# A change to a kernel

A Trainium2 kernel in Tile for eight cores. Each change is traced through the code before it is run; then its result is given, and at the end why.

## The inputs

From the reference program:

~~~python
kernel_name = 'mk_sandwich_d1_jaxref_r8_1c7572'
~~~

The reference program's inputs, by name, type and shape, before any split over the cores:

~~~text
L0_attn_hidden_states: bfloat16 [2, 1024, 128]
L0_attn_W_basis: bfloat16 [64, 128]
L0_attn_W_v: bfloat16 [128, 128]
L0_attn_b_v: bfloat16 [128]
L0_attn_W_o: bfloat16 [128, 128]
L0_attn_b_o: bfloat16 [128]
L0_ffn_gate_w: bfloat16 [64, 128]
L0_ffn_gate_bias: bfloat16 [64]
L0_ffn_Wg: bfloat16 [64, 88, 128]
L0_ffn_Wu: bfloat16 [64, 88, 128]
L0_ffn_Wd: bfloat16 [64, 128, 88]
L0_ffn_Sg: bfloat16 [176, 128]
L0_ffn_Su: bfloat16 [176, 128]
L0_ffn_Sd: bfloat16 [128, 176]
~~~

## The kernel

This version passes the check below.

~~~python
import concourse.bass as bass
from concourse import mybir
BF = mybir.dt.bfloat16
F32 = mybir.dt.float32
ACT = mybir.ActivationFunctionType
ALU = mybir.AluOpType
AX = mybir.AxisListType
NEG = -1.0e30
EPS = 1e-5
EVAC = {1, 3, 5, 8, 10, 12, 14, 16, 18}
POOL_SU = {1, 3, 5}
POOL_R = {0, 2, 4, 6, 8, 10, 12, 14, 16, 18}
def input_shard_spec():
    return {"L0_attn_hidden_states": ("core_a", None, None)}
def kernel(tc, ins, outs):
    with tc.manual_schedule():
        _body(tc, tc.nc, ins, outs[0])
def _body(tc, nc, ins, out):
    x_d = ins["L0_attn_hidden_states"][0].rearrange("(f p n) c -> p f n c", f=2, p=128)
    wg_d = ins["L0_ffn_Wg"][:, :, :].rearrange("e i h -> (e i) h")
    wu_d = ins["L0_ffn_Wu"][:, :, :].rearrange("e i h -> (e i) h")
    wd_d = ins["L0_ffn_Wd"][:, :, :]
    with (
        tc.sbuf_pool(name="const", bufs=1) as cp,
        tc.sbuf_pool(name="work", bufs=1) as wp,
        tc.sbuf_pool(name="ffn", bufs=8) as fp,
        tc.psum_pool(name="ps", bufs=1) as ps,
    ):
        def bank(k, dt=F32, name="b"):
            return ps.tile([128, 512 if dt == F32 else 1024], dt, tag=f"b{k}", name=f"{name}_{k}")
        def wt(shape, dt, name):
            return wp.tile(shape, dt, name=name)
        def ct(shape, dt, name):
            return cp.tile(shape, dt, name=name)
        x_sb = ct([128, 2, 4, 128], BF, "x_sb")
        wb = ct([64, 128], BF, "wb")
        wo = ct([128, 128], BF, "wo")
        wv = ct([128, 128], BF, "wv")
        bv = ct([128, 1], BF, "bv")
        bo = ct([1, 128], BF, "bo")
        gw = ct([64, 128], BF, "gw")
        gb = ct([1, 64], BF, "gb")
        sd = ct([128, 176], BF, "sd")
        wgT = ct([128, 5632], BF, "wgT")
        wuT = ct([128, 5632], BF, "wuT")
        wd = ct([128, 128, 44], BF, "wd")
        sgT = ct([128, 176], BF, "sgT")
        suT = ct([128, 176], BF, "suT")
        zt = ct([128, 256], BF, "zt")
        nc.gpsimd.memset(zt[:], 0.0)
        nc.sync.dma_start(out=x_sb[:, 0], in_=x_d[:, 0])
        nc.scalar.dma_start(out=x_sb[:, 1], in_=x_d[:, 1])
        nc.sync.dma_start(out=wb[:], in_=ins["L0_attn_W_basis"][:, :])
        nc.sync.dma_start(out=wo[:], in_=ins["L0_attn_W_o"][:, :])
        nc.gpsimd.dma_start(out=wv[:], in_=ins["L0_attn_W_v"][:, :])
        nc.gpsimd.dma_start(out=bv[:], in_=ins["L0_attn_b_v"][:].rearrange("(p o) -> p o", o=1))
        nc.gpsimd.dma_start(out=bo[:], in_=ins["L0_attn_b_o"][:].rearrange("(o p) -> o p", o=1))
        nc.sync.dma_start_transpose(out=wgT[:], in_=wg_d)
        nc.sync.dma_start(out=gw[:], in_=ins["L0_ffn_gate_w"][:, :])
        nc.sync.dma_start(out=gb[:], in_=ins["L0_ffn_gate_bias"][:].rearrange("(o p) -> o p", o=1))
        nc.sync.dma_start_transpose(out=wuT[:], in_=wu_d)
        nc.sync.dma_start(out=wd[0:128:2], in_=wd_d[:, :, 0:44])
        nc.sync.dma_start(out=wd[1:128:2], in_=wd_d[:, :, 44:88])
        nc.sync.dma_start(out=sd[:], in_=ins["L0_ffn_Sd"][:, :])
        nc.sync.dma_start_transpose(out=sgT[:], in_=ins["L0_ffn_Sg"][:, :])
        nc.sync.dma_start_transpose(out=suT[:], in_=ins["L0_ffn_Su"][:, :])
        j_ve = nc.vector.snap(nc.vector.partition_id() % 4)
        epst = ct([128, 1], F32, "epst")
        nc.vector.memset(epst[:], EPS)
        ones = ct([128, 128], BF, "ones")
        nc.vector.memset(ones[:], 1.0)
        halft = ct([128, 1], F32, "halft")
        nc.vector.memset(halft[:], 0.5)
        ones1 = ct([1, 128], BF, "ones1")
        nc.vector.memset(ones1[:], 1.0)
        vaug = ct([128, 8, 129], BF, "vaug")
        nc.vector.memset(vaug[:, :, 128:129], 1.0)
        scr = ct([128, 1], F32, "scr")
        nc.scalar.activation(scr[:], epst[:], ACT.Sqrt)
        m_ac = nc.scalar.snap((3 - nc.scalar.partition_id() % 4) * 128)
        ident = ct([128, 128], BF, "ident")
        nc.gpsimd.affine_select(
            out=ident[:], in_=ones[:], pattern=[[-1, 128]], compare_op=ALU.is_equal, fill=0.0,
            base=0, channel_multiplier=1,
        )
        ident32 = ct([128, 128], F32, "ident32")
        wq = ct([128, 7, 128], BF, "wq")
        wk = ct([128, 7, 128], BF, "wk")
        for t, sgn in ((wq, 1), (wk, -1)):
            for a, b, base in ((0, 4, 0), (4, 7, -1)):
                nc.gpsimd.affine_select(
                    out=t[:, a:b, :], in_=zt[:, 0:128].unsqueeze(1).to_broadcast([128, b - a, 128]),
                    pattern=[[0, b - a], [-sgn, 128]], compare_op=ALU.is_ge, fill=NEG,
                    base=base, channel_multiplier=sgn,
                )
        wq_f = wq[:].rearrange("p n q -> p (n q)")
        wk_f = wk[:].rearrange("p n q -> p (n q)")
        mq = ct([128, 512], BF, "mq")
        mk_ = ct([128, 512], BF, "mk")
        pws = [bank(0)]
        def spin(k, n=256):
            for _ in range(k):
                nc.tensor.matmul(pws[0][:, 0:n], lhsT=zt[:, 0:128], rhs=zt[:, 0:n], start=True, stop=True)
        spin(15)
        pA = bank(1)
        nc.tensor.matmul(pA[:, 0:128], lhsT=wb[:], rhs=wb[:], start=True, stop=True)
        pT = bank(2, BF)
        nc.tensor.transpose(pT[:, 0:128], wo[:], ident[:])
        A_sb = ct([128, 128], BF, "A_sb")
        woT = ct([128, 128], BF, "woT")
        spin(4)
        xn = ct([128, 8, 128], BF, "xn")
        xnT = ct([128, 8, 128], BF, "xnT")
        xqT = ct([128, 256], BF, "xqT")
        xnT_flat = xnT[:].rearrange("p b q -> p (b q)")
        st = [wt([128, 4, 6], F32, f"st{f}") for f in range(2)]
        mv = [wt([128, 4, 2], F32, f"mv{f}") for f in range(2)]
        sdv = [wt([128, 4], F32, f"sdv{f}") for f in range(2)]
        rs = [wt([128, 4], F32, f"rs{f}") for f in range(2)]
        nmr = [wt([128, 4], F32, f"nmr{f}") for f in range(2)]
        def stats(f, n):
            nc.vector.bn_stats(st[f][:, n, :], x_sb[:, f, n, :])
        def aggr(f, n):
            nc.vector.bn_aggr(mv[f][:, n, :], st[f][:, n, :])
        def root(f):
            nc.scalar.activation(sdv[f][:], mv[f][:, :, 1], ACT.Sqrt, bias=epst[:])
        def recip(f):
            nc.vector.reciprocal(rs[f][:], sdv[f][:])
        def negmean(f):
            nc.vector.scalar_tensor_tensor(nmr[f][:], mv[f][:, :, 0], -1.0, rs[f][:], ALU.mult, ALU.mult)
        def norm(f, n, eng):
            o, i = xn[:, f * 4 + n, :], x_sb[:, f, n, :]
            if eng is nc.scalar:
                nc.scalar.activation(o, i, ACT.Identity, scale=rs[f][:, n : n + 1], bias=nmr[f][:, n : n + 1])
            else:
                eng.tensor_scalar(o, i, mv[f][:, n, 0:1], rs[f][:, n : n + 1], ALU.subtract, ALU.mult)
        def turn(f, px):
            for n in range(4):
                nc.tensor.transpose(px[:, n * 128 : (n + 1) * 128], xn[:, f * 4 + n, :], ident[:])
        dst0 = xnT[:, 0:4, :].rearrange("p b c -> p (b c)")
        dst1 = xnT[:, 4:8, :].rearrange("p b c -> p (b c)")
        qT = wt([128, 256], BF, "qT")
        M_sb = ct([128, 128], BF, "M_sb")
        bbc = ct([128, 128], F32, "bbc")
        for n in range(4):
            stats(0, n)
        for n in range(4):
            aggr(0, n)
        root(0)
        stats(1, 0)
        recip(0)
        stats(1, 1)
        negmean(0)
        norm(0, 1, nc.vector)
        norm(0, 2, nc.vector)
        stats(1, 2)
        stats(1, 3)
        nc.scalar.copy(mq[:], wq_f[:, bass.ds(m_ac, 512)])
        norm(0, 0, nc.scalar)
        norm(0, 3, nc.gpsimd)
        nc.scalar.copy(woT[:], pT[:, 0:128])
        nc.scalar.copy(A_sb[:], pA[:, 0:128])
        pM = bank(4)
        nc.tensor.matmul(pM[:, 0:128], lhsT=wv[:], rhs=woT[:], start=True, stop=True)
        px0 = bank(5, BF)
        turn(0, px0)
        pSA = bank(6)
        nc.tensor.matmul(pSA[:], lhsT=ident[:], rhs=mq[:], start=True, stop=False, skip_group_check=True)
        for n in range(4):
            aggr(1, n)
        root(1)
        nc.scalar.copy(M_sb[:], pM[:, 0:128])
        nc.vector.tensor_copy(xqT[:, 0:128], px0[:, bass.ds(j_ve * 128, 128)])
        nc.scalar.copy(dst0[:], px0[:, 0:512])
        pQA = bank(3)
        nc.tensor.matmul(pQA[:, 0:128], lhsT=A_sb[:], rhs=xqT[:, 0:128], start=True, stop=True)
        recip(1)
        norm(1, 3, nc.gpsimd)
        negmean(1)
        norm(1, 1, nc.vector)
        norm(1, 2, nc.vector)
        nc.gpsimd.tensor_copy(ident32[:], ident[:])
        nc.scalar.copy(qT[:, 0:128], pQA[:, 0:128])
        norm(1, 0, nc.scalar)
        spin(3)
        def scores_t(k, grp):
            f = 0 if grp < 2 else 1
            qh = 0 if grp == 0 else 1
            pS = bank(k)
            if grp != 1:
                nc.tensor.matmul(
                    pS[:], lhsT=ident[:], rhs=mk_[:], start=True, stop=False, skip_group_check=True
                )
            for n in range(4):
                nc.tensor.matmul(
                    pS[:, n * 128 : (n + 1) * 128], lhsT=xnT[:, f * 4 + n, :], rhs=qT[:, qh * 128 : (qh + 1) * 128],
                    start=(grp == 1 and n == 0), stop=False, skip_group_check=True,
                )
            return pS
        def probs(grp, pS):
            qh = 0 if grp == 0 else 1
            nc.tensor.matmul(
                pS[:].rearrange("p (n q) -> p n q", n=4),
                lhsT=negm[:, qh : qh + 1].to_broadcast([128, 128]),
                rhs=ident[:].unsqueeze(1).to_broadcast([128, 4, 128]),
                start=False, stop=True, skip_group_check=True,
            )
        def expo(grp, pS):
            pe = wt([128, 4, 128], BF, f"pe{grp}")
            nc.scalar.activation(pe[:].rearrange("p n q -> p (n q)"), pS[:], ACT.Exp, scale=0.125)
            return pe
        def vproj(f, pV):
            for n in range(4):
                nc.tensor.matmul(
                    pV[:, n * 128 : (n + 1) * 128], lhsT=xnT[:, f * 4 + n, :], rhs=M_sb[:],
                    start=(n == 0), stop=(n == 3), skip_group_check=True,
                )
        def values(f, pV):
            nc.vector.tensor_tensor(
                vaug[:, f * 4 : f * 4 + 4, 0:128], pV[:].rearrange("p (n c) -> p n c", n=4),
                bbc[:].unsqueeze(1).to_broadcast([128, 4, 128]), ALU.add,
            )
        negm = wt([128, 2], BF, "negm")
        nc.tensor.matmul(pSA[:], lhsT=qT[:, 0:128], rhs=xnT_flat[:, 0:512], start=False, stop=True, skip_group_check=True)
        pV0 = bank(5)
        vproj(0, pV0)
        px1 = bank(1, BF)
        turn(1, px1)
        nc.vector.tensor_reduce(negm[:, 0:1], pSA[:], AX.X, ALU.max, negate=True)
        nc.vector.tensor_copy(xqT[:, 128:256], px1[:, bass.ds(j_ve * 128, 128)])
        nc.vector.tensor_copy(dst1[:], px1[:, 0:512])
        nc.scalar.copy(mk_[:], wk_f[:, bass.ds(m_ac, 512)])
        pB = bank(2)
        nc.tensor.matmul(pB[:, 0:128], lhsT=bv[:].to_broadcast([128, 128]), rhs=woT[:], start=True, stop=False)
        pSB1 = bank(3)
        nc.tensor.matmul(pSB1[:], lhsT=ident[:], rhs=mq[:], start=True, stop=False, skip_group_check=True)
        pQB = bank(7)
        nc.tensor.matmul(pQB[:, 0:128], lhsT=A_sb[:], rhs=xqT[:, 128:256], start=True, stop=True)
        nc.vector.tensor_copy(qT[:, 128:256], pQB[:, 0:128])
        nc.tensor.matmul(pB[:, 0:128], lhsT=ones1[:], rhs=bo[:], start=False, stop=True)
        nc.scalar.copy(bbc[:], pB[:, 0:128])
        nc.scalar.activation(scr[:], epst[:], ACT.Exp)
        pSB0 = bank(0)
        nc.tensor.matmul(pSB0[:], lhsT=qT[:, 128:256], rhs=xnT_flat[:, 0:512], start=True, stop=True)
        nc.tensor.matmul(pSB1[:], lhsT=qT[:, 128:256], rhs=xnT_flat[:, 512:1024], start=False, stop=True, skip_group_check=True)
        mB = wt([128, 2], F32, "mB")
        nc.vector.tensor_reduce(mB[:, 0:1], pSB0[:], AX.X, ALU.max)
        nc.vector.tensor_reduce(mB[:, 1:2], pSB1[:], AX.X, ALU.max)
        nc.vector.tensor_reduce(negm[:, 1:2], mB[:], AX.X, ALU.max, negate=True)
        pS0 = scores_t(4, 0)
        probs(0, pS0)
        pe0 = expo(0, pS0)
        values(0, pV0)
        pS1 = scores_t(2, 1)
        pS2 = scores_t(1, 2)
        pV1 = bank(6)
        vproj(1, pV1)
        values(1, pV1)
        def attend(pO, srcs, k, total):
            for pe, base in srcs:
                for n in range(4):
                    nc.tensor.matmul(
                        pO[:, 0:129], lhsT=pe[:, n, :], rhs=vaug[:, base + n, :],
                        start=(k == 0), stop=(k == total - 1),
                    )
                    k += 1
        pO = [None, None]
        probs(1, pS1)
        probs(2, pS2)
        pO[0] = bank(5, name="pO")
        attend(pO[0], [(pe0, 0)], 0, 4)
        pe1 = expo(1, pS1)
        pe2 = expo(2, pS2)
        nc.scalar.activation(scr[:], epst[:], ACT.Sqrt)
        pO[1] = bank(6, name="pO")
        attend(pO[1], [(pe1, 0)], 0, 8)
        attend(pO[1], [(pe2, 4)], 4, 8)
        SE = float(EPS ** 0.5)
        hT = ct([128, 256], BF, "hT")
        hTl = ct([128, 256], BF, "hTl")
        x1 = [wt([128, 128], F32, f"x1{b}") for b in range(2)]
        hh = [wt([128, 128], BF, f"hh{b}") for b in range(2)]
        hl = [wt([128, 128], BF, f"hl{b}") for b in range(2)]
        h32 = [wt([128, 128], F32, f"h32{b}") for b in range(2)]
        w = [wt([128, 128], F32, f"w{b}") for b in range(2)]
        cols = {}
        def col(name, b, n=1):
            if (name, b) not in cols:
                cols[name, b] = wt([128, n], F32, f"{name}{b}")
            return cols[name, b]
        xqs = [x_sb[:, b, bass.ds(j_ve, 1), :].rearrange("p o c -> p (o c)") for b in range(2)]
        def ln_a(b):
            nc.vector.tensor_scalar(col("es", b)[:], pO[b][:, 128:129], SE, 0.0, ALU.mult, ALU.add)
            nc.vector.bn_stats(col("st1", b, 6)[:], pO[b][:, 0:128])
            nc.gpsimd.tensor_tensor(col("e1", b)[:], col("es", b)[:], col("es", b)[:], ALU.mult)
            nc.vector.bn_aggr(col("mv1", b, 2)[:], col("st1", b, 6)[:])
            if b == 0:
                nc.gpsimd.tensor_tensor(col("ve1", b)[:], col("mv1", b, 2)[:, 1:2], col("e1", b)[:], ALU.add)
                nc.gpsimd.tensor_tensor(col("sd1", b)[:], col("ve1", b)[:], halft[:], ALU.pow)
            else:
                nc.scalar.activation(col("sd1", b)[:], col("mv1", b, 2)[:, 1:2], ACT.Sqrt, bias=col("e1", b)[:])
        def ln_e(b):
            if b == 1:
                nc.gpsimd.tensor_tensor(col("ve1", b)[:], col("mv1", b, 2)[:, 1:2], col("e1", b)[:], ALU.add)
            nc.gpsimd.tensor_tensor(col("e2", b)[:], col("ve1", b)[:], epst[:], ALU.mult)
        def ln_w(b):
            nc.vector.scalar_tensor_tensor(w[b][:], xqs[b], col("sd1", b)[:], pO[b][:, 0:128], ALU.mult, ALU.add)
        def ln_s(b):
            nc.vector.bn_stats(col("st2", b, 6)[:], w[b][:])
        def ln_g(b):
            nc.vector.bn_aggr(col("mv2", b, 2)[:], col("st2", b, 6)[:])
            nc.scalar.activation(col("sd2", b)[:], col("mv2", b, 2)[:, 1:2], ACT.Sqrt, bias=col("e2", b)[:])
        def ln_r(b):
            nc.vector.reciprocal(col("r2", b)[:], col("sd2", b)[:])
        def ln_h(b):
            nc.vector.tensor_scalar(
                hh[b][:], w[b][:], col("mv2", b, 2)[:, 0:1], col("r2", b)[:], ALU.subtract, ALU.mult
            )
        def resid(b):
            nc.gpsimd.tensor_scalar(
                x1[b][:], w[b][:], col("mv1", b, 2)[:, 0:1], col("r1", b)[:], ALU.subtract, ALU.mult
            )
        def route(b):
            V = nc.vector
            th, sc, sf = col("th", b, 64), col("sc", b, 64), col("sf", b, 64)
            m1, sf2, m2 = col("m1", b, 8), col("sf2", b, 64), col("m2", b, 8)
            gs, t8, gm, mk = col("gs", b, 8), col("t8", b, 8), col("gm", b, 8), col("mk", b, 64)
            v8, mr, wsel, ws = col("v8", b, 8), col("mr", b, 64), col("wsel", b, 64), col("ws", b)
            yield V.scalar_tensor_tensor(sf[:], th[:], 0.5, gbias[:], ALU.mult, ALU.add)
            nc.gpsimd.tensor_scalar(sc[:], th[:], 0.5, 0.5, ALU.mult, ALU.add)
            yield V.tensor_reduce(m1[:], sf[:].rearrange("p (g e) -> p g e", g=8), AX.X, ALU.max)
            yield V.match_replace(sf2[:], m1[:], sf[:], NEG)
            yield V.tensor_reduce(m2[:], sf2[:].rearrange("p (g e) -> p g e", g=8), AX.X, ALU.max)
            yield V.tensor_tensor(gs[:], m1[:], m2[:], ALU.add)
            yield V.max(t8[:], gs[:])
            yield V.tensor_scalar(gm[:], gs[:], t8[:, 3:4], None, ALU.is_ge)
            yield V.tensor_tensor(
                mk[:].rearrange("p (g e) -> p g e", g=8), sf[:].rearrange("p (g e) -> p g e", g=8),
                gm[:].unsqueeze(2).to_broadcast([128, 8, 8]), ALU.mult,
            )
            yield V.max(v8[:], mk[:])
            yield V.match_replace(mr[:], v8[:], mk[:], NEG)
            yield V.scalar_tensor_tensor(wsel[:], mr[:], 0.5 * NEG, sc[:], ALU.is_le, ALU.mult, accum_out=ws[:])
            yield V.tensor_scalar(ws[:], ws[:], 1e-20, None, ALU.add)
            yield V.reciprocal(ws[:], ws[:])
            rw = wt([128, 64, 2], BF, f"rw{b}")
            cols["rw", b] = rw
            yield V.tensor_scalar(
                rw[:], wsel[:].unsqueeze(2).to_broadcast([128, 64, 2]), ws[:], 2.5, ALU.mult, ALU.mult
            )
        def step(g, n=1):
            for _ in range(n):
                next(g, None)
        gbias = ct([128, 64], F32, "gbias")
        gwc = ct([64, 128], F32, "gwc")
        gwT = ct([128, 64], F32, "gwT")
        gst = wt([64, 6], F32, "gst")
        gmv = wt([64, 2], F32, "gmv")
        nc.vector.bn_stats(gst[:], gw[:])
        nc.vector.bn_aggr(gmv[:], gst[:])
        nc.vector.tensor_scalar(gwc[:], gw[:], gmv[:, 0:1], 0.5, ALU.subtract, ALU.mult)
        ln_a(0)
        ln_a(1)
        ln_e(0)
        ln_e(1)
        pG = bank(4)
        nc.tensor.matmul(pG[:, 0:64], lhsT=ones1[:], rhs=gb[:], start=True, stop=True)
        pT2 = bank(7)
        nc.tensor.transpose(pT2[:, 0:64], gwc[:], ident32[0:64, 0:64])
        nc.scalar.activation(gbias[:], pG[:, 0:64], ACT.Identity, bias=halft[:])
        nc.scalar.copy(gwT[:], pT2[:, 0:64])
        pW = bank(0)
        wT = ct([128, 256], F32, "wT")
        for b in range(2):
            ln_w(b)
            nc.tensor.transpose(pW[:, b * 128 : (b + 1) * 128], w[b][:], ident32[:])
        ln_s(0)
        ln_s(1)
        ln_g(0)
        ln_g(1)
        nc.scalar.copy(wT[:], pW[:, 0:256])
        pL = bank(1)
        for b in range(2):
            nc.tensor.matmul(
                pL[:, b * 64 : (b + 1) * 64], lhsT=wT[:, b * 128 : (b + 1) * 128], rhs=gwT[:], start=True, stop=True
            )
        for b in range(2):
            nc.vector.reciprocal(col("r1", b)[:], col("sd1", b)[:])
        nc.scalar.activation(scr[:], epst[:], ACT.Silu)
        ln_r(0)
        ln_r(1)
        ln_h(0)
        ln_h(1)
        for b in range(2):
            nc.scalar.activation(col("th", b, 64)[:], pL[:, b * 64 : (b + 1) * 64], ACT.Tanh, scale=col("r2", b)[:])
        resid(0)
        resid(1)
        pH = bank(2, BF, "pH")
        for b in range(2):
            nc.tensor.transpose(pH[:, b * 128 : (b + 1) * 128], hh[b][:], ident[:])
        nc.vector.tensor_copy(hT[:], pH[:, 0:256])
        ring = [0]
        def nxt():
            k = ring[0] % 6
            ring[0] += 1
            return k
        def gate_up(u):
            pg = bank(nxt(), name="pg")
            pu = bank(nxt(), name="pu")
            rows = (128, 128) if u < 22 else (128, 48)
            for pp, wT, sT in ((pg, wgT, sgT), (pu, wuT, suT)):
                for ci in range(2):
                    lhsT = (
                        wT[:, 2 * u + ci : 5632 : 44] if u < 22 else sT[:, ci * 128 : ci * 128 + rows[ci]]
                    )
                    nc.tensor.matmul(
                        pp[0 : rows[ci], ci * 256 : (ci + 1) * 256], lhsT=lhsT, rhs=hT[:], start=True, stop=True
                    )
            s = fp.tile([128, 512], BF, name="s")
            h0 = wt([128, 512], BF, f"h0_{u}")
            if u == 22:
                todo[u] = []
                for ci in range(2):
                    r = rows[ci]
                    sl = slice(ci * 256, (ci + 1) * 256)
                    nc.scalar.activation(s[0:r, sl], pg[0:r, sl], ACT.Silu)
                    todo[u].append((nc.vector, h0[0:r, sl], s[0:r, sl], pu[0:r, sl]))
                return h0
            nc.scalar.activation(s[:], pg[:], ACT.Silu)
            if u in EVAC:
                ub = fp.tile([128, 512], BF, name="ub")
                nc.scalar.copy(ub[:], pu[:])
                todo[u] = [(nc.gpsimd if u in POOL_SU else nc.vector, h0[:], s[:], ub[:])]
            else:
                todo[u] = [(nc.vector, h0[:], s[:], pu[:])]
            return h0
        todo = {}
        def mult(u):
            for eng, o, a, b in todo.pop(u):
                eng.tensor_tensor(o, a, b, ALU.mult)
        hids = {}
        def weigh(u):
            if u == 22:
                hids[u] = h0s[u]
                return
            hids[u] = wt([128, 512], BF, f"hid_{u}")
            eng = nc.gpsimd if u in POOL_R else nc.vector
            eng.tensor_tensor(hids[u][:], h0s[u][:], R2f, ALU.mult)
        h0s = {}
        r0 = route(0)
        r1 = route(1)
        def steps(n):
            for _ in range(n):
                step(r0)
                step(r1)
        ring[0] = 3
        h0s[0] = gate_up(0)
        steps(4)
        mult(0)
        h0s[1] = gate_up(1)
        mult(1)
        h0s[2] = gate_up(2)
        steps(4)
        mult(2)
        h0s[3] = gate_up(3)
        mult(3)
        steps(3)
        h0s[4] = gate_up(4)
        mult(4)
        h0s[5] = gate_up(5)
        mult(5)
        steps(9)
        h0s[6] = gate_up(6)
        mult(6)
        PRE = 7
        pR = bank(7)
        for b in range(2):
            nc.tensor.matmul(
                pR[:, b * 128 : (b + 1) * 128], lhsT=cols["rw", b][:].rearrange("p e f -> p (e f)"), rhs=ident[:],
                start=True, stop=True,
            )
        R2 = ct([128, 2, 256], BF, "R2")
        nc.scalar.copy(R2[:], pR[:, 0:256].unsqueeze(1).to_broadcast([128, 2, 256]))
        R2f = R2[:].rearrange("p a t -> p (a t)")
        order = [u for u in range(PRE, 15)] + [22] + [u for u in range(15, 22)]
        full = list(range(PRE)) + order
        po = []
        sdT = ct([128, 2, 128], BF, "sdT")
        def down(u, blks=(0, 1)):
            for blk in blks:
                for ci in range(2):
                    r = 128 if u < 22 or ci == 0 else 48
                    wap = wd[:, :, 2 * u + ci] if u < 22 else sdT[0:r, ci, :]
                    nc.tensor.matmul(
                        po[blk][:, 0:128],
                        lhsT=hids[u][0:r, ci * 256 + blk * 128 : ci * 256 + (blk + 1) * 128],
                        rhs=wap, start=(u == full[0] and ci == 0), stop=(u == full[-1] and ci == 1),
                    )
        nd = 0
        nw = 0
        for i, u in enumerate(order):
            if u == 12:
                pT3 = bank(nxt(), BF)
                nc.tensor.transpose(pT3[:, 0:128], sd[:, 0:128], ident[:])
                nc.tensor.transpose(pT3[0:48, 128:256], sd[:, 128:176], ident[:])
                nc.scalar.copy(sdT[:, 0, :], pT3[:, 0:128])
                nc.scalar.copy(sdT[0:48, 1, :], pT3[0:48, 128:256])
            h0s[u] = gate_up(u)
            mult(u)
            for _ in range(2):
                if nw < PRE + i:
                    weigh(full[nw])
                    nw += 1
            if i >= 3:
                if not po:
                    po.extend([bank(6, name="po"), bank(7, name="po")])
                k = 0
                while nd < nw - 2 and k < 2:
                    down(full[nd])
                    nd += 1
                    k += 1
        while nw < 23:
            weigh(full[nw])
            nw += 1
        for u in full[nd:21]:
            down(u)
        for blk in range(2):
            for u in full[21:]:
                down(u, (blk,))
        ov = out[:, :, :].rearrange("b (f p n) c -> p f b (n c)", f=2, p=128)
        nc.scalar.activation(scr[:], epst[:], ACT.Sqrt)
        pbs = [po[b][:, 0:128] for b in range(2)]
        y = [col("y", b, 128) for b in range(2)]
        mine = [ct([128, 128], BF, f"mine{b}") for b in range(2)]
        every = [ct([128, 8, 128], BF, f"every{b}") for b in range(2)]
        for b in range(2):
            nc.vector.bn_stats(col("stf", b, 6)[:], pbs[b])
            nc.vector.bn_aggr(col("mvf", b, 2)[:], col("stf", b, 6)[:])
            nc.scalar.activation(col("sdf", b)[:], col("mvf", b, 2)[:, 1:2], ACT.Sqrt, bias=epst[:])
            nc.vector.tensor_scalar(y[b][:], pbs[b], col("mvf", b, 2)[:, 0:1], None, ALU.subtract)
            nc.vector.reciprocal(col("rf", b)[:], col("sdf", b)[:])
            nc.vector.scalar_tensor_tensor(mine[b][:], y[b][:], col("rf", b)[:], x1[b][:], ALU.mult, ALU.add)
        with tc.collective(replica_groups=[list(range(8))], shared_outs=[every[0][:], every[1][:]], sems=2) as cc:
            for b in range(2):
                cc.remote_dma_broadcast_einops(every[b][:], mine[b][:], remote_sem=cc.sems[b], repeat="R p c -> S p R c")
            for b in range(2):
                cc.wait_inc(cc.sems[b], 16, acquire=[every[b][:]])
        for b in range(2):
            eng = nc.sync if b == 0 else nc.scalar
            eng.dma_start(out=ov[:, b], in_=every[b][:].rearrange("p (b n) c -> p b (n c)", b=2))
~~~

## The check

Each version is built for the chip and then run in the instruction-level simulator with its race detector on. The run must end, and the outputs must be finite and agree with the reference within bounds. A version can fail by a data race, a semaphore race, a deadlock, NaN or inf, wrong values, a read of memory that it has not written, or a refusal by the build. The simulator fills memory that was never written with NaN and refuses most reads of bytes that still belong to an earlier tile. Tile gives a tile its slot at its first write; tiles of one tag take their slots in the order in which the code first writes them, while other ready work may be reordered; a deadlock over slots is found when the kernel is built. The race detector takes semaphore waits and drains, with what follows from them, as order. Queue order serves between TensorE's matmuls and transposes, except in the row-tile case below; on another engine it does not order a compute instruction's write after an earlier compute instruction's read, whatever the distance. It also counts as data races, when nothing orders them, two engines on one PSUM bank and 32-partition quadrant, reads included; two matmuls from different row tiles of one tiling mode into one bank and quadrant; and two Pool instructions in which different Q7 cores both read or both write the same 16 partitions, the cores being counted from each operand's start partition. A wait on an engine's compute instruction covers its earlier compute instructions. Most reads of SBUF or PSUM bytes last written under another tensor's name are refused, padding included.

## Change 1, to the kernel above

~~~diff
--- before.py
+++ after.py
@@ -50,11 +50,11 @@
         nc.gpsimd.memset(zt[:], 0.0)
         nc.sync.dma_start(out=x_sb[:, 0], in_=x_d[:, 0])
         nc.scalar.dma_start(out=x_sb[:, 1], in_=x_d[:, 1])
+        nc.scalar.dma_start(out=bo[:], in_=ins["L0_attn_b_o"][:].rearrange("(o p) -> o p", o=1))
         nc.sync.dma_start(out=wb[:], in_=ins["L0_attn_W_basis"][:, :])
         nc.sync.dma_start(out=wo[:], in_=ins["L0_attn_W_o"][:, :])
         nc.gpsimd.dma_start(out=wv[:], in_=ins["L0_attn_W_v"][:, :])
         nc.gpsimd.dma_start(out=bv[:], in_=ins["L0_attn_b_v"][:].rearrange("(p o) -> p o", o=1))
-        nc.gpsimd.dma_start(out=bo[:], in_=ins["L0_attn_b_o"][:].rearrange("(o p) -> o p", o=1))
         nc.sync.dma_start_transpose(out=wgT[:], in_=wg_d)
         nc.sync.dma_start(out=gw[:], in_=ins["L0_ffn_gate_w"][:, :])
         nc.sync.dma_start(out=gb[:], in_=ins["L0_ffn_gate_bias"][:].rearrange("(o p) -> o p", o=1))
@@ -71,13 +71,15 @@
         nc.vector.memset(ones[:], 1.0)
         halft = ct([128, 1], F32, "halft")
         nc.vector.memset(halft[:], 0.5)
+        mhalf = ct([128, 1], F32, "mhalf")
+        nc.vector.memset(mhalf[:], -0.5)
         ones1 = ct([1, 128], BF, "ones1")
         nc.vector.memset(ones1[:], 1.0)
         vaug = ct([128, 8, 129], BF, "vaug")
         nc.vector.memset(vaug[:, :, 128:129], 1.0)
         scr = ct([128, 1], F32, "scr")
         nc.scalar.activation(scr[:], epst[:], ACT.Sqrt)
-        m_ac = nc.scalar.snap((3 - nc.scalar.partition_id() % 4) * 128)
+        m_pe = nc.tensor.snap((3 - nc.tensor.partition_id() % 4) * 128)
         ident = ct([128, 128], BF, "ident")
         nc.gpsimd.affine_select(
             out=ident[:], in_=ones[:], pattern=[[-1, 128]], compare_op=ALU.is_equal, fill=0.0,
@@ -86,22 +88,23 @@
         ident32 = ct([128, 128], F32, "ident32")
         wq = ct([128, 7, 128], BF, "wq")
         wk = ct([128, 7, 128], BF, "wk")
-        for t, sgn in ((wq, 1), (wk, -1)):
-            for a, b, base in ((0, 4, 0), (4, 7, -1)):
-                nc.gpsimd.affine_select(
-                    out=t[:, a:b, :], in_=zt[:, 0:128].unsqueeze(1).to_broadcast([128, b - a, 128]),
-                    pattern=[[0, b - a], [-sgn, 128]], compare_op=ALU.is_ge, fill=NEG,
-                    base=base, channel_multiplier=sgn,
-                )
-        wq_f = wq[:].rearrange("p n q -> p (n q)")
-        wk_f = wk[:].rearrange("p n q -> p (n q)")
-        mq = ct([128, 512], BF, "mq")
-        mk_ = ct([128, 512], BF, "mk")
-        pws = [bank(0)]
+        def triangle(t, sgn, part):
+            a, b, base = ((0, 4, 0), (4, 7, -1))[part]
+            nc.gpsimd.affine_select(
+                out=t[:, a:b, :], in_=zt[:, 0:128].unsqueeze(1).to_broadcast([128, b - a, 128]),
+                pattern=[[0, b - a], [-sgn, 128]], compare_op=ALU.is_ge, fill=NEG,
+                base=base, channel_multiplier=sgn,
+            )
+        triangle(wq, 1, 0)
+        triangle(wq, 1, 1)
+        triangle(wk, -1, 0)
+        mq = wq[:].rearrange("p n q -> p (n q)")[:, bass.ds(m_pe, 512)]
+        mk_ = wk[:].rearrange("p n q -> p (n q)")[:, bass.ds(m_pe, 512)]
+        pws = [bank(3)]
         def spin(k, n=256):
             for _ in range(k):
                 nc.tensor.matmul(pws[0][:, 0:n], lhsT=zt[:, 0:128], rhs=zt[:, 0:n], start=True, stop=True)
-        spin(15)
+        spin(14)
         pA = bank(1)
         nc.tensor.matmul(pA[:, 0:128], lhsT=wb[:], rhs=wb[:], start=True, stop=True)
         pT = bank(2, BF)
@@ -134,69 +137,85 @@
                 nc.scalar.activation(o, i, ACT.Identity, scale=rs[f][:, n : n + 1], bias=nmr[f][:, n : n + 1])
             else:
                 eng.tensor_scalar(o, i, mv[f][:, n, 0:1], rs[f][:, n : n + 1], ALU.subtract, ALU.mult)
-        def turn(f, px):
-            for n in range(4):
+        def turn(f, px, tiles):
+            for n in tiles:
                 nc.tensor.transpose(px[:, n * 128 : (n + 1) * 128], xn[:, f * 4 + n, :], ident[:])
         dst0 = xnT[:, 0:4, :].rearrange("p b c -> p (b c)")
         dst1 = xnT[:, 4:8, :].rearrange("p b c -> p (b c)")
         qT = wt([128, 256], BF, "qT")
         M_sb = ct([128, 128], BF, "M_sb")
         bbc = ct([128, 128], F32, "bbc")
+        brow = ct([1, 128], BF, "brow")
         for n in range(4):
             stats(0, n)
         for n in range(4):
             aggr(0, n)
         root(0)
         stats(1, 0)
+        stats(1, 1)
         recip(0)
-        stats(1, 1)
+        norm(0, 3, nc.gpsimd)
+        stats(1, 2)
         negmean(0)
-        norm(0, 1, nc.vector)
-        norm(0, 2, nc.vector)
-        stats(1, 2)
         stats(1, 3)
-        nc.scalar.copy(mq[:], wq_f[:, bass.ds(m_ac, 512)])
+        nc.scalar.copy(A_sb[:], pA[:, 0:128])
+        nc.scalar.copy(woT[:], pT[:, 0:128])
         norm(0, 0, nc.scalar)
-        norm(0, 3, nc.gpsimd)
-        nc.scalar.copy(woT[:], pT[:, 0:128])
-        nc.scalar.copy(A_sb[:], pA[:, 0:128])
         pM = bank(4)
         nc.tensor.matmul(pM[:, 0:128], lhsT=wv[:], rhs=woT[:], start=True, stop=True)
-        px0 = bank(5, BF)
-        turn(0, px0)
-        pSA = bank(6)
-        nc.tensor.matmul(pSA[:], lhsT=ident[:], rhs=mq[:], start=True, stop=False, skip_group_check=True)
+        pB = bank(2)
+        nc.tensor.matmul(pB[:, 0:128], lhsT=bv[:].to_broadcast([128, 128]), rhs=woT[:], start=True, stop=False)
+        nc.tensor.matmul(pB[:, 0:128], lhsT=ones1[:], rhs=bo[:], start=False, stop=True)
+        spin(2)
         for n in range(4):
             aggr(1, n)
         root(1)
         nc.scalar.copy(M_sb[:], pM[:, 0:128])
-        nc.vector.tensor_copy(xqT[:, 0:128], px0[:, bass.ds(j_ve * 128, 128)])
-        nc.scalar.copy(dst0[:], px0[:, 0:512])
-        pQA = bank(3)
-        nc.tensor.matmul(pQA[:, 0:128], lhsT=A_sb[:], rhs=xqT[:, 0:128], start=True, stop=True)
+        nc.scalar.copy(brow[:], pB[0:1, 0:128])
+        nc.scalar.copy(bbc[:], pB[:, 0:128])
+        norm(0, 1, nc.vector)
+        norm(0, 2, nc.vector)
+        triangle(wk, -1, 1)
+        px0 = bank(5, BF)
+        turn(0, px0, (0, 3, 1, 2))
+        pSA = bank(6)
+        nc.tensor.matmul(pSA[:], lhsT=ident[:], rhs=mq, start=True, stop=False, skip_group_check=True)
+        pSB1 = bank(3)
+        nc.tensor.matmul(pSB1[:], lhsT=ident[:], rhs=mq, start=True, stop=False, skip_group_check=True)
         recip(1)
         norm(1, 3, nc.gpsimd)
-        negmean(1)
-        norm(1, 1, nc.vector)
-        norm(1, 2, nc.vector)
         nc.gpsimd.tensor_copy(ident32[:], ident[:])
+        for n in range(3):
+            norm(1, n, nc.vector)
+        nc.scalar.copy(dst0[:], px0[:, 0:512])
+        nc.vector.tensor_copy(xqT[:, 0:128], px0[:, bass.ds(j_ve * 128, 128)])
+        px1 = bank(1, BF)
+        turn(1, px1, range(4))
+        pQA = bank(4)
+        nc.tensor.matmul(pQA[:, 0:128], lhsT=A_sb[:], rhs=xqT[:, 0:128], start=True, stop=True)
+        nc.vector.tensor_copy(xqT[:, 128:256], px1[:, bass.ds(j_ve * 128, 128)])
         nc.scalar.copy(qT[:, 0:128], pQA[:, 0:128])
-        norm(1, 0, nc.scalar)
-        spin(3)
-        def scores_t(k, grp):
+        nc.scalar.copy(dst1[:], px1[:, 0:512])
+        nc.scalar.activation(scr[:], epst[:], ACT.Exp)
+        pV0 = bank(2)
+        nc.tensor.matmul(
+            pV0[:].rearrange("p (n c) -> p n c", n=4), lhsT=ones1[:],
+            rhs=brow[:].unsqueeze(1).to_broadcast([1, 4, 128]), start=True, stop=False, skip_group_check=True,
+        )
+        pQB = bank(7)
+        nc.tensor.matmul(pQB[:, 0:128], lhsT=A_sb[:], rhs=xqT[:, 128:256], start=True, stop=True)
+        nc.vector.tensor_copy(qT[:, 128:256], pQB[:, 0:128])
+        nc.tensor.matmul(pSA[:], lhsT=qT[:, 0:128], rhs=xnT_flat[:, 0:512], start=False, stop=True, skip_group_check=True)
+        def keymask(pS):
+            nc.tensor.matmul(pS[:], lhsT=ident[:], rhs=mk_, start=True, stop=False, skip_group_check=True)
+        def scores_t(pS, grp):
             f = 0 if grp < 2 else 1
             qh = 0 if grp == 0 else 1
-            pS = bank(k)
-            if grp != 1:
-                nc.tensor.matmul(
-                    pS[:], lhsT=ident[:], rhs=mk_[:], start=True, stop=False, skip_group_check=True
-                )
             for n in range(4):
                 nc.tensor.matmul(
                     pS[:, n * 128 : (n + 1) * 128], lhsT=xnT[:, f * 4 + n, :], rhs=qT[:, qh * 128 : (qh + 1) * 128],
                     start=(grp == 1 and n == 0), stop=False, skip_group_check=True,
                 )
-            return pS
         def probs(grp, pS):
             qh = 0 if grp == 0 else 1
             nc.tensor.matmul(
@@ -213,49 +232,8 @@
             for n in range(4):
                 nc.tensor.matmul(
                     pV[:, n * 128 : (n + 1) * 128], lhsT=xnT[:, f * 4 + n, :], rhs=M_sb[:],
-                    start=(n == 0), stop=(n == 3), skip_group_check=True,
+                    start=(f == 1 and n == 0), stop=(n == 3), skip_group_check=True,
                 )
-        def values(f, pV):
-            nc.vector.tensor_tensor(
-                vaug[:, f * 4 : f * 4 + 4, 0:128], pV[:].rearrange("p (n c) -> p n c", n=4),
-                bbc[:].unsqueeze(1).to_broadcast([128, 4, 128]), ALU.add,
-            )
-        negm = wt([128, 2], BF, "negm")
-        nc.tensor.matmul(pSA[:], lhsT=qT[:, 0:128], rhs=xnT_flat[:, 0:512], start=False, stop=True, skip_group_check=True)
-        pV0 = bank(5)
-        vproj(0, pV0)
-        px1 = bank(1, BF)
-        turn(1, px1)
-        nc.vector.tensor_reduce(negm[:, 0:1], pSA[:], AX.X, ALU.max, negate=True)
-        nc.vector.tensor_copy(xqT[:, 128:256], px1[:, bass.ds(j_ve * 128, 128)])
-        nc.vector.tensor_copy(dst1[:], px1[:, 0:512])
-        nc.scalar.copy(mk_[:], wk_f[:, bass.ds(m_ac, 512)])
-        pB = bank(2)
-        nc.tensor.matmul(pB[:, 0:128], lhsT=bv[:].to_broadcast([128, 128]), rhs=woT[:], start=True, stop=False)
-        pSB1 = bank(3)
-        nc.tensor.matmul(pSB1[:], lhsT=ident[:], rhs=mq[:], start=True, stop=False, skip_group_check=True)
-        pQB = bank(7)
-        nc.tensor.matmul(pQB[:, 0:128], lhsT=A_sb[:], rhs=xqT[:, 128:256], start=True, stop=True)
-        nc.vector.tensor_copy(qT[:, 128:256], pQB[:, 0:128])
-        nc.tensor.matmul(pB[:, 0:128], lhsT=ones1[:], rhs=bo[:], start=False, stop=True)
-        nc.scalar.copy(bbc[:], pB[:, 0:128])
-        nc.scalar.activation(scr[:], epst[:], ACT.Exp)
-        pSB0 = bank(0)
-        nc.tensor.matmul(pSB0[:], lhsT=qT[:, 128:256], rhs=xnT_flat[:, 0:512], start=True, stop=True)
-        nc.tensor.matmul(pSB1[:], lhsT=qT[:, 128:256], rhs=xnT_flat[:, 512:1024], start=False, stop=True, skip_group_check=True)
-        mB = wt([128, 2], F32, "mB")
-        nc.vector.tensor_reduce(mB[:, 0:1], pSB0[:], AX.X, ALU.max)
-        nc.vector.tensor_reduce(mB[:, 1:2], pSB1[:], AX.X, ALU.max)
-        nc.vector.tensor_reduce(negm[:, 1:2], mB[:], AX.X, ALU.max, negate=True)
-        pS0 = scores_t(4, 0)
-        probs(0, pS0)
-        pe0 = expo(0, pS0)
-        values(0, pV0)
-        pS1 = scores_t(2, 1)
-        pS2 = scores_t(1, 2)
-        pV1 = bank(6)
-        vproj(1, pV1)
-        values(1, pV1)
         def attend(pO, srcs, k, total):
             for pe, base in srcs:
                 for n in range(4):
@@ -264,15 +242,39 @@
                         start=(k == 0), stop=(k == total - 1),
                     )
                     k += 1
-        pO = [None, None]
+        negm = wt([128, 2], BF, "negm")
+        mB = wt([128, 2], F32, "mB")
+        pS0, pSB0 = bank(5), bank(0)
+        keymask(pS0)
+        nc.tensor.matmul(pSB0[:], lhsT=qT[:, 128:256], rhs=xnT_flat[:, 0:512], start=True, stop=True)
+        nc.tensor.matmul(pSB1[:], lhsT=qT[:, 128:256], rhs=xnT_flat[:, 512:1024], start=False, stop=True, skip_group_check=True)
+        nc.vector.tensor_reduce(negm[:, 0:1], pSA[:], AX.X, ALU.max, negate=True)
+        nc.vector.tensor_reduce(mB[:, 0:1], pSB0[:], AX.X, ALU.max)
+        nc.vector.tensor_reduce(mB[:, 1:2], pSB1[:], AX.X, ALU.max)
+        nc.vector.tensor_reduce(negm[:, 1:2], mB[:], AX.X, ALU.max, negate=True)
+        scores_t(pS0, 0)
+        vproj(0, pV0)
+        nc.scalar.copy(vaug[:, 0:4, 0:128], pV0[:].rearrange("p (n c) -> p n c", n=4))
+        pS2 = bank(1)
+        keymask(pS2)
+        probs(0, pS0)
+        pe0 = expo(0, pS0)
+        pS1 = bank(4)
+        scores_t(pS1, 1)
+        pV1 = bank(0)
+        vproj(1, pV1)
+        nc.vector.tensor_tensor(
+            vaug[:, 4:8, 0:128], pV1[:].rearrange("p (n c) -> p n c", n=4),
+            bbc[:].unsqueeze(1).to_broadcast([128, 4, 128]), ALU.add,
+        )
         probs(1, pS1)
+        pe1 = expo(1, pS1)
+        scores_t(pS2, 2)
         probs(2, pS2)
-        pO[0] = bank(5, name="pO")
+        pe2 = expo(2, pS2)
+        nc.scalar.activation(scr[:], epst[:], ACT.Silu)
+        pO = [bank(6, name="pO"), bank(7, name="pO")]
         attend(pO[0], [(pe0, 0)], 0, 4)
-        pe1 = expo(1, pS1)
-        pe2 = expo(2, pS2)
-        nc.scalar.activation(scr[:], epst[:], ACT.Sqrt)
-        pO[1] = bank(6, name="pO")
         attend(pO[1], [(pe1, 0)], 0, 8)
         attend(pO[1], [(pe2, 4)], 4, 8)
         SE = float(EPS ** 0.5)
@@ -290,28 +292,27 @@
             return cols[name, b]
         xqs = [x_sb[:, b, bass.ds(j_ve, 1), :].rearrange("p o c -> p (o c)") for b in range(2)]
         def ln_a(b):
-            nc.vector.tensor_scalar(col("es", b)[:], pO[b][:, 128:129], SE, 0.0, ALU.mult, ALU.add)
+            s = pO[b][:, 128:129]
             nc.vector.bn_stats(col("st1", b, 6)[:], pO[b][:, 0:128])
-            nc.gpsimd.tensor_tensor(col("e1", b)[:], col("es", b)[:], col("es", b)[:], ALU.mult)
+            nc.vector.tensor_scalar(col("es", b)[:], s, SE, None, ALU.mult)
             nc.vector.bn_aggr(col("mv1", b, 2)[:], col("st1", b, 6)[:])
-            if b == 0:
-                nc.gpsimd.tensor_tensor(col("ve1", b)[:], col("mv1", b, 2)[:, 1:2], col("e1", b)[:], ALU.add)
-                nc.gpsimd.tensor_tensor(col("sd1", b)[:], col("ve1", b)[:], halft[:], ALU.pow)
-            else:
-                nc.scalar.activation(col("sd1", b)[:], col("mv1", b, 2)[:, 1:2], ACT.Sqrt, bias=col("e1", b)[:])
-        def ln_e(b):
-            if b == 1:
-                nc.gpsimd.tensor_tensor(col("ve1", b)[:], col("mv1", b, 2)[:, 1:2], col("e1", b)[:], ALU.add)
-            nc.gpsimd.tensor_tensor(col("e2", b)[:], col("ve1", b)[:], epst[:], ALU.mult)
+            nc.vector.scalar_tensor_tensor(
+                col("ve1", b)[:], col("es", b)[:], col("es", b)[:], col("mv1", b, 2)[:, 1:2], ALU.mult, ALU.add
+            )
+            nc.gpsimd.tensor_tensor(col("sd1", b)[:], col("ve1", b)[:], halft[:], ALU.pow)
         def ln_w(b):
             nc.vector.scalar_tensor_tensor(w[b][:], xqs[b], col("sd1", b)[:], pO[b][:, 0:128], ALU.mult, ALU.add)
         def ln_s(b):
             nc.vector.bn_stats(col("st2", b, 6)[:], w[b][:])
         def ln_g(b):
             nc.vector.bn_aggr(col("mv2", b, 2)[:], col("st2", b, 6)[:])
-            nc.scalar.activation(col("sd2", b)[:], col("mv2", b, 2)[:, 1:2], ACT.Sqrt, bias=col("e2", b)[:])
-        def ln_r(b):
-            nc.vector.reciprocal(col("r2", b)[:], col("sd2", b)[:])
+        def ln_v(b):
+            nc.vector.scalar_tensor_tensor(
+                col("ve2", b)[:], col("ve1", b)[:], EPS, col("mv2", b, 2)[:, 1:2], ALU.mult, ALU.add
+            )
+            nc.gpsimd.tensor_tensor(col("r2", b)[:], col("ve2", b)[:], mhalf[:], ALU.pow)
+        def ln_r1(b):
+            nc.vector.reciprocal(col("r1", b)[:], col("sd1", b)[:])
         def ln_h(b):
             nc.vector.tensor_scalar(
                 hh[b][:], w[b][:], col("mv2", b, 2)[:, 0:1], col("r2", b)[:], ALU.subtract, ALU.mult
@@ -361,43 +362,55 @@
         nc.vector.tensor_scalar(gwc[:], gw[:], gmv[:, 0:1], 0.5, ALU.subtract, ALU.mult)
         ln_a(0)
         ln_a(1)
-        ln_e(0)
-        ln_e(1)
+        r0 = route(0)
+        r1 = route(1)
         pG = bank(4)
         nc.tensor.matmul(pG[:, 0:64], lhsT=ones1[:], rhs=gb[:], start=True, stop=True)
-        pT2 = bank(7)
+        pT2 = bank(5)
         nc.tensor.transpose(pT2[:, 0:64], gwc[:], ident32[0:64, 0:64])
         nc.scalar.activation(gbias[:], pG[:, 0:64], ACT.Identity, bias=halft[:])
         nc.scalar.copy(gwT[:], pT2[:, 0:64])
-        pW = bank(0)
-        wT = ct([128, 256], F32, "wT")
-        for b in range(2):
-            ln_w(b)
-            nc.tensor.transpose(pW[:, b * 128 : (b + 1) * 128], w[b][:], ident32[:])
+        wT = ct([128, 2, 128], F32, "wT")
+        pW = [bank(0), bank(4)]
+        pL = [bank(1), bank(5)]
+        pH = bank(2, BF, "pH")
+        def turn_w(b):
+            nc.tensor.transpose(pW[b][:, 0:128], w[b][:], ident32[:])
+            nc.scalar.copy(wT[:, b, :], pW[b][:, 0:128])
+        def logits(b):
+            nc.tensor.matmul(pL[b][:, 0:64], lhsT=wT[:, b, :], rhs=gwT[:], start=True, stop=True)
+        def tanh(b):
+            nc.scalar.activation(col("th", b, 64)[:], pL[b][:, 0:64], ACT.Tanh, scale=col("r2", b)[:])
+        def turn_h(b):
+            nc.tensor.transpose(pH[:, b * 128 : (b + 1) * 128], hh[b][:], ident[:])
+        spin(6)
+        ln_w(0)
+        turn_w(0)
         ln_s(0)
+        ln_r1(0)
+        ln_g(0)
+        spin(3)
+        logits(0)
+        ln_w(1)
+        ln_v(0)
+        turn_w(1)
         ln_s(1)
-        ln_g(0)
+        ln_r1(1)
         ln_g(1)
-        nc.scalar.copy(wT[:], pW[:, 0:256])
-        pL = bank(1)
-        for b in range(2):
-            nc.tensor.matmul(
-                pL[:, b * 64 : (b + 1) * 64], lhsT=wT[:, b * 128 : (b + 1) * 128], rhs=gwT[:], start=True, stop=True
-            )
-        for b in range(2):
-            nc.vector.reciprocal(col("r1", b)[:], col("sd1", b)[:])
-        nc.scalar.activation(scr[:], epst[:], ACT.Silu)
-        ln_r(0)
-        ln_r(1)
+        ln_v(1)
+        spin(2)
+        logits(1)
+        spin(2)
         ln_h(0)
+        turn_h(0)
+        tanh(0)
+        step(r0, 2)
         ln_h(1)
-        for b in range(2):
-            nc.scalar.activation(col("th", b, 64)[:], pL[:, b * 64 : (b + 1) * 64], ACT.Tanh, scale=col("r2", b)[:])
+        tanh(1)
+        step(r0, 1)
+        turn_h(1)
         resid(0)
         resid(1)
-        pH = bank(2, BF, "pH")
-        for b in range(2):
-            nc.tensor.transpose(pH[:, b * 128 : (b + 1) * 128], hh[b][:], ident[:])
         nc.vector.tensor_copy(hT[:], pH[:, 0:256])
         ring = [0]
         def nxt():
@@ -447,8 +460,6 @@
             eng = nc.gpsimd if u in POOL_R else nc.vector
             eng.tensor_tensor(hids[u][:], h0s[u][:], R2f, ALU.mult)
         h0s = {}
-        r0 = route(0)
-        r1 = route(1)
         def steps(n):
             for _ in range(n):
                 step(r0)
@@ -472,7 +483,9 @@
         steps(9)
         h0s[6] = gate_up(6)
         mult(6)
-        PRE = 7
+        h0s[7] = gate_up(7)
+        mult(7)
+        PRE = 8
         pR = bank(7)
         for b in range(2):
             nc.tensor.matmul(
~~~

### Trace

1. Hunks in order.
 - The `bo` load moves from the gpsimd queue to the scalar queue.
 - `mhalf` [128,1] F32 is added, and `m_ac` on ScalarE becomes `m_pe` on TensorE.
 - `triangle` replaces the mask loop. `mq`/`mk_` become register-offset views of `wq`/`wk`. `pws` moves from `bank(0)` to `bank(3)`, and `spin(15)` becomes `spin(14)`.
 - The front half is reordered. `brow` is new; pB is on b2, px0 on b5, pSA on b6, pSB1 on b3, px1 on b1, pQA on b4, pV0 on b2, pQB on b7.
 - The attention half is reordered: pS0 b5, pSB0 b0, pS2 b1, pS1 b4, pV1 b0, pO b6 and b7.
 - The LN helpers use `pow` on Pool, and `r2` comes from `mhalf`.
 - The router part splits pW (b0, b4) and pL (b1, b5), adds `spin(6)`, `spin(3)`, `spin(2)`, `spin(2)`, and steps `r0` early.
 - `r0`/`r1` are created earlier. `gate_up(7)` joins the prefix, and `PRE = 8`.

2. `bo`: the new scalar-queue load writes it whole. Its reader is `matmul(pB[:, 0:128], lhsT=ones1[:], rhs=bo[:], ...)`. Both name the same tile, so Tile places the wait. Closed.

3. Mask views. Could the offset run past the tile? `m_pe` is (3 - id%4)*128, so 384, 256, 128 or 0. With length 512 the end is at most 896, which is 7*128, the row of `wq`. The operand is a TensorE moving operand in SBUF with 512 columns, and the register is snapped on `nc.tensor`, the engine that uses it. `triangle(wq,1,0)` and `triangle(wq,1,1)` write blocks 0..3 and 4..6 before the first use in pSA. For `wk`, part 0 is written early and part 1 after `norm(0, 2, nc.vector)`. The first `keymask(pS0)` comes later in the code, so all seven blocks have a writer. Closed.

4. `brow` and the bias in pV0. pB receives bv·woT with start=True, then ones1·bo with start=False. `brow` is copied from partition 0 and `bbc` from all partitions. All rows of pB are equal, because the stationary operand is broadcast, so row 0 serves. pV0 then opens its bank with ones1·brow, start=True over 4×128 = 512 columns. `vproj(0, pV0)` has start false, since `f == 1` is false, so it adds. The Trainium skill's PSUM page says a flagged first matmul clears the bits of the bank and later unflagged ones accumulate where the bit is set; all 512 columns were written. For f=1, pV1 starts at n=0, which clears the bank's bits; n=1..3 then find clear bits and overwrite. Bias for f=1 comes from `bbc`. Numerically sound.

5. LN. `ve1` = es·es + var with `es` as the pointer scalar, `sd1` = ve1^0.5, `ve2` = ve1·EPS + var2, `r2` = ve2^-0.5. This equals the former reciprocal of Sqrt(var2 + EPS·ve1). `mhalf` is written by a vector memset. Pool operands are all in SBUF. Closed.

6. Router generators. `step(r0, 2)` follows `tanh(0)`, and `gbias` is written before. The later `steps` give 4+4+3+9 = 20 trips, enough for the 16 yields of each route, and `next(g, None)` tolerates exhaustion. Closed.

7. Prefix. `PRE = 8` makes `full` equal 0..7, then 8..14, 22, 15..21: 23 entries. `while nw < 23` and `full[21:]` still fit. The ring begins at 3 and hands out only banks 0..5, so `pR` on b7 is untouched. Closed.

8. Bank tags, each with `bufs=1`. Taking the first writes in code order:
 - b0: pSB0, pV1, pW[0].
 - b1: pA, px1, pS2, pL[0].
 - b2: pT, pB, pV0, pH.
 - b4: pM, pQA, pS1, pG, pW[1].
 - b5: px0, pS0, pT2, pL[1].
 - b6: pSA, pO[0]. b7: pQB, pO[1].
 In each list the last access of a tile precedes the first write of the next. For b5, pS0's last read is `expo(0, pS0)`, ahead of the pT2 transpose; pT2's read into `gwT` is ahead of `logits(1)`. For b4, `gbias` reads pG before `turn_w(1)`.

9. b3 remains. Its tiles are `pws[0]` from `pws = [bank(3)]`, then `pSB1 = bank(3)`, then ring tiles from the first `gate_up`. The accessors of `pws[0]` are the lines `nc.tensor.matmul(pws[0][:, 0:n], ...)` inside `spin`. Calls in code order are `spin(14)`, `spin(4)`, `spin(2)` after the pB pair, then pSB1's opening matmul, and much later `spin(6)`, `spin(3)`, `spin(2)`, `spin(2)`.

10. Question: is `pws[0]` given another tile before `spin(6)`? A list is used, which would allow it, but no line in the kernel or the diff assigns `pws[0]` after its creation. The only other bank-3 call before the late spins is pSB1, bound to its own name. So `spin(6)` writes the first b3 tile.

11. Consequence. The slot of a tile is freed by a release that depends on all of its accessors. The accessors of `pws[0]` include the final `spin(2)` ahead of `ln_h(0)`. The tag has one slot, so the first write of pSB1, `matmul(pSB1[:], lhsT=ident[:], rhs=mq, start=True, ...)`, needs that release. The late spins are TensorE instructions that stand behind pSB1's first write in the same stream, and `with tc.manual_schedule():` keeps the order as written. Thus pSB1 waits for the late spins, and the late spins wait behind pSB1.

12. Could the late spins be moved ahead? They read only `zt`, so data would permit it, but the body is under a manual schedule and instructions stay in code order on the engine. Before the change the question did not arise: `pws` was b0, the last spin was `spin(3)` after the pQA matmul, and `pSB0 = bank(0)` was first written after it.

13. Could it show up otherwise, as wrong data? If the late spins were allowed to write physical bank 3, pSB1 would already be consumed by `tensor_reduce(mB[:, 1:2], pSB1[:], ...)`, and nothing would be spoiled. So the numbers are harmless; the fault is one of slot ownership. Slot deadlocks are found when the kernel is built, ahead of any simulation.

14. Weighing. The mask views, bias seeding, powers and ring counts close. The b3 slot cycle does not depend on timing and is met first, at the build. The expected outcome is a refusal by deadlock: pSB1 cannot get b3 while `pws[0]` still has the accessors of `spin(6)` to the last `spin(2)` ahead of it. The remaining doubt is whether the builder releases an old tile sooner than its last accessor.

Verdict before the run: it deadlocks (chance of passing: 5 in 100).

### Result

The version deadlocked.

~~~text
concourse.bass_interp.DeadlockException: Deadlock detected!
Tile b_3_260 (needed by I-261, InstMatmult from kernel.py::184) is waiting for a slot of tag 'b3' of pool 'ps' (bufs=1); all of that tag's slots are held by b_3_172.
If the tiles on a line above must be live at the same time, raise bufs= for their tag or give some of them another tag.
Core 0, ins I-271, InstMatmult from kernel.py::142 deadlocked waiting for instruction I-261, InstMatmult from kernel.py::184 to start in instruction I-271
Core 0, ins I-272, InstMatmult from kernel.py::142 deadlocked waiting for instruction I-271, InstMatmult from kernel.py::142 to start in instruction I-272
Core 0, ins I-273, InstMatmult from kernel.py::142 deadlocked waiting for instruction I-272, InstMatmult from kernel.py::142 to start in instruction I-273
Core 0, ins I-276, InstMatmult from kernel.py::195 deadlocked waiting for instruction I-274, InstMatmult from kernel.py::142 to start in instruction I-276
Core 0, ins I-277, InstTensorCopy from kernel.py::196 deadlocked waiting for instruction I-272, InstMatmult from kernel.py::142 to complete in instruction I-277
Core 0, ins I-277, InstTensorCopy from kernel.py::196 deadlocked waiting for instruction I-274, InstMatmult from kernels/t
~~~

## Trying a fix

Steps 9 to 11 found it: b_3_172 is the tile in `pws[0]`, b_3_260 is `pSB1`, first written by I-261. The late spins hold the only slot of `b3`. A repair gives them a tile first written after `pSB1`'s last read and before the ring's first `b3` tile.

~~~diff
--- before.py
+++ after.py
@@ -384,4 +384,5 @@
         def turn_h(b):
             nc.tensor.transpose(pH[:, b * 128 : (b + 1) * 128], hh[b][:], ident[:])
+        pws[0] = bank(3)
         spin(6)
         ln_w(0)
~~~

The early tile now ends with `spin(2)` ahead of `pSB1`. The new one waits only for `mB[:, 1:2]`, reduced earlier, and ends before `gate_up(0)` takes `b3`. Banks 0, 1, 2, 4 and 5 hold the LN and router tiles and 6 and 7 hold `pO`, so nothing overlaps. Left over are faults the build never reached: the register-offset mask operands, the bias seeded through `brow`, the Pool powers. The slot lists of the other tags close on a recount. Chance of passing: 87 in 100.

The patched version passed the check.

The run confirms the slot order around the new tile; the patched version was not run on a chip. The patch cures the fault and gives up no part of the change. It adds one dependence: the late spins follow the `tensor_reduce` of `pSB1`. The forecast lists as "Left over" some "faults the build never reached"; the check found none in them, though no run tested those hunks alone.

## Why change 1 failed

A one-slot tag passes to its next tile only after every access to the old tile, by Tile's release rule. Under a manual schedule, an access that stands later on the same in-order engine than the next tile's first write closes a cycle.

Before the change the warm-up tile was on b0, and its last spin, `spin(3)`, stood before the first write of `pSB0 = bank(0)`.

On a chip. The build stops while the instructions are being ordered, so no program exists and nothing reaches a chip.

The trace in hindsight. The trace's verdict was right, and by the real cause, in steps 9 to 11.

Step 6 has one number wrong: `route` has 14 yields, not 16. The 20 trips still exhaust both generators, so its conclusion stands. Step 8 leaves out `pR`, the `po` tiles and the ring tiles, which does not touch the cause.

The result settles step 14's doubt: the builder did not release the warm-up tile before its last accessor. The patched version passed with the other hunks in place, which agrees with steps 2 to 8 finding no other fault that the check reports.

To carry over. When a change moves a long-lived scratch tile, such as a warm-up target, to a one-slot tag and adds later uses of it, list every access to that tile and check that none must come after the first write of the tag's next tile, either by its place on the same in-order engine under a manual schedule or through a wait.
